# A change to a kernel

A Trainium2 kernel in raw Bass. Each change is traced through the code before it is run; then its result is given, and at the end why.

## The inputs

From the reference program:

~~~python
kernel_name = 'mk_xattn_seq_d1_seqx_r4_f74cc1'
~~~

The reference program's inputs, by name, type and shape:

~~~text
x: float32 [128, 128, 256]
ctx_1024: float32 [128, 128, 256]
mask_BxSxS2_fk0: float32 [128, 128, 128]
L0_xattn_Wq: float32 [256, 256]
L0_xattn_bq: float32 [256]
L0_xattn_Wk: float32 [256, 256]
L0_xattn_bk: float32 [256]
L0_xattn_Wv: float32 [256, 256]
L0_xattn_bv: float32 [256]
L0_xattn_Wo: float32 [256, 256]
L0_xattn_bo: float32 [256]
L0_xattn_Wg: float32 [256, 256]
L0_xattn_bg: float32 [256]
L0_xattn_W1: float32 [1024, 256]
L0_xattn_b1: float32 [1024]
L0_xattn_W2: float32 [256, 1024]
L0_xattn_b2: float32 [256]
L0_xattn_g1: float32 [256]
L0_xattn_be1: float32 [256]
L0_xattn_g2: float32 [256]
L0_xattn_be2: float32 [256]
~~~

## The kernel

This version passes the check below. Parts that the changes do not touch are left out, as marked.

~~~python
from contextlib import ExitStack
import concourse.bass as bass
from concourse import mybir
ALU = mybir.AluOpType
# ... lines 5 to 17 stand in the diff
HIDDEN_TICKS = (1, 3, 5, 8)
# ... lines 19 to 26 stand in the diff
    return not (isinstance(g, int) and g == 0)
def is_at(i, n):
    return isinstance(i, int) and i == n
def head_of(c, h):
    return 8 * (h // 2) + 2 * c + h % 2
def xattn_block(nc, x, memory, mask, wqT, wkT, wvT, woT, wgT, w1T, w2T,
                vectors, rows, identity, out):
    B, S, D = x.shape
    FF = w1T.shape[1]
    H = 16
    HD = D // H
    GB = 2
    GROUPS = B // GB
    ROWS = GB * S
    KT = D // P
    FT = FF // P
    CH = 4
    CPB = H // CH
    CHUNKS = GB * CPB
    HJ = FT // 2
    assert S == P and D == 2 * P and CHUNKS == 8 and HJ == 4
    x_rows = x.rearrange("(g b) s d -> g s b d", b=GB)
    mem_cols = memory.rearrange("(k p) (g r) -> g p k r", p=P, r=ROWS)
    mask_rows = mask.rearrange("(g b) s t -> g s b t", b=GB)
    out_rows = out.rearrange("(g b) s d -> g s b d", b=GB)
    with ExitStack() as ctx:
        def sb(name, shape, dt=F32):
            return ctx.enter_context(nc.sbuf_tensor(name, shape, dt))
        def bank(name):
            return ctx.enter_context(nc.psum_tensor(name, [P, 512], F32))
        def sem(name):
            return ctx.enter_context(nc.semaphore(name))
        ident = sb("ident", [P, P])
        vector_cols, at = {}, 0
        vec = sb("vec", [P, sum(n for _, n in VECTORS)])
# ... lines 62 to 68 stand in the diff
        weights = {}
        for n, cols in (("q", KT * D), ("k", KT * D), ("v", KT * D), ("o", KT * D), ("g", KT * D),
                        ("1", KT * FF), ("2", FT * D)):
            weights[n] = (sb(f"w{n}_hi", [P, cols], F32R), sb(f"w{n}_lo", [P, cols], F32R))
        def tiles(n, k):
            return [w[:, :].rearrange("p (k n) -> p k n", k=k) for w in weights[n]]
        wq, wk, wv, wo, wg = (tiles(n, KT) for n in "qkvog")
# ... lines 76 to 107 stand in the diff
        hid = sb("hid", [P, 2, 2, ROWS])
        hT = [sb("hT_hi", [P, FT, ROWS], F32R), sb("hT_lo", [P, FT, ROWS], F32R)]
        y = sb("y", [P, GB, D])
        score_ps = [bank("score_ps0"), bank("score_ps1")]
        turn_ps = [bank("turn_ps0"), bank("turn_ps1")]
# ... lines 113 to 115 left out
        by_tile = [w[:, :].rearrange("p (k r) -> p k r", k=KT) for w in work]
        value_tiles = value_ps[:, :].rearrange("p (k r) -> p k r", k=KT)
        by_seq = [w[:, :].rearrange("p (b n) -> p b n", b=GB) for w in work]
        vec_loaded, row_loaded, ident_loaded = sem("vec_loaded"), sem("row_loaded"), sem("ident_loaded")
# ... lines 120 to 149 stand in the diff
            if isinstance(i, int):
                return min(max(i + 1, 0), GROUPS), min(max(i - 1, 0), GROUPS)
            return i + 1, i - 1
# ... lines 153 to 165 left out
        SETUP = {"q": (wqT, KT), "k": (wkT, KT), "v": (wvT, KT), "o": (woT, KT), "g": (wgT, KT),
                 "1": (w1T, KT), "2": (w2T, FT)}
        SPLIT_AT = {n: j + 1 for j, n in enumerate(SETUP)}
        SHIFTED = "qkv1"
        SHIFTS_AT = {"q": ffn_ps[:, 0:KT], "k": score_ps[0][:, 0:KT], "v": score_ps[1][:, 0:D],
                     "1": value_ps[:, 0:FT]}
        TERMS = 3
        def raw(name):
# ... lines 174 to 177 left out
            at, n = {"q": (0, 1), "k": (1, 1), "v": (2, 1), "o": (3, 1), "1": (4, 4)}[name]
# ... lines 179 to 181 left out
        def _(sp):
            def load_weight(name):
                src, k = SETUP[name]
                sp.dma_start(raw(name).rearrange("p (k n) -> p k n", k=k),
                             src.rearrange("(k p) n -> p k n", p=P)).then_inc(weight_loaded[name], 16)
            sp.dma_start(x_in[:], x_rows[0]).then_inc(x_loaded, 16)
            sp.dma_start(vec[:], vectors).then_inc(vec_loaded, 16)
            load_weight("q")
            sp.dma_start(ident[:], identity).then_inc(ident_loaded, 16)
            load_weight("k")
            load_weight("v")
            sp.dma_start(row[:].rearrange("p n d -> p (n d)"),
                         rows.rearrange("(a d) -> a d", a=1).broadcast_to([P, 4 * D])
                         ).then_inc(row_loaded, 16)
            sp.dma_start(mask_in[:], mask_rows[0]).then_inc(mask_loaded, 16)
            load_weight("o")
            load_weight("g")
            sp.dma_start(mem_in[:], mem_cols[0]).then_inc(mem_loaded, 16)
            sp.dma_start(x_res[:], x_rows[0]).then_inc(xres_loaded, 16)
            load_weight("1")
            load_weight("2")
            def known(i, low, high):
                return not isinstance(i, int) or low <= i < high
            def iteration(i, norm, front, attn_, out_, ffn):
                if front:
                    sp.wait_ge(q_split, i + 2)
                    for r in range(CPB):
                        if later(i + 1):
                            sp.wait_ge(scores_ready, CHUNKS * i + CPB + r + 1)
                        for j, high_low in enumerate((1, 0, 0)):
                            sp.dma_start(q_stack[32 * j:32 * j + 32, r].bitcast(F32),
                                         q[high_low][32 * r:32 * r + 32].bitcast(F32)
                                         ).then_inc(q_stacked, 16)
# ... lines 215 to 226 stand in the diff
                if known(i, 1, GROUPS):
                    sp.wait_ge(resid_ready, i)
                    sp.dma_start(x_res[:], x_rows[i]).then_inc(xres_loaded, 16)
                if known(i, -1, GROUPS - 2):
                    sp.wait_ge(bias_ready, i + 2)
                    sp.dma_start(mask_in[:], mask_rows[i + 2]).then_inc(mask_loaded, 16)
                if known(i, -2, GROUPS - 3):
                    sp.wait_ge(ln1_ready, i + 3)
                    sp.dma_start(x_in[:], x_rows[i + 3]).then_inc(x_loaded, 16)
                if ffn:
                    sp.wait_ge(y_summed, i - 1)
                    sp.dma_start(out_rows[i - 2], y[:]).then_inc(y_stored, 16)
            run(sp, iteration, ahead=3)
            sp.wait_ge(y_stored, 16 * GROUPS)
        @block.scalar
        def _(act):
            act.wait_ge(vec_loaded, 16)
            act.wait_ge(ident_loaded, 16)
            for k in range(KT):
                last = act.activation(be1w[:, k, :], ident[:], ACT.Identity, bias=be1c[:, k:k + 1],
                                      scale=0.0)
            last.then_inc(be1w_set, 1)
            def split_high(src, dst, ready, count, free, freed, done):
                act.wait_ge(ready, count)
                if freed is not None:
                    act.wait_ge(free, freed)
                act.activation(dst[:], src, ACT.Copy).then_inc(done, 1)
            def exponentials(i, k):
                act.wait_ge(scores_masked, CHUNKS * i + k + 1)
                for h in range(CH):
                    last = act.activation(scores[:, k, h, :], scores[:, k, h, :], ACT.Exp,
                                          bias=row_min[:, k, h:h + 1], scale=-1.0,
                                          accum_out=row_sum[:, k, h:h + 1])
                last.then_inc(exps_ready, 1)
            def copy_turned(g, k):
                act.wait_ge(probs_turned, CHUNKS * g + k + 1)
                if k >= CPB or later(g):
# ... lines 264 to 273 stand in the diff
                                   g if later(g) else None, x_hi)
                    if attn_ and t == EXP_TICKS[0]:
                        exponentials(i, 0)
                    if is_at(i, 2) and t == 0:
                        act.wait_ge(shift_added, 4)
                    if attn_ and t == 7:
                        copy_turned(i, TURN_TICKS.index(t))
                    if ffn and t in RELU_TICKS:
                        g, n = i - 2, RELU_TICKS.index(t)
                        act.wait_ge(hid_ready, HJ * g + n + 1)
                        if n >= 2 or later(g):
                            act.wait_ge(hid_split, HJ * g + n - 1)
                        for j in range(2):
                            last = act.activation(hid[:, n % 2, j, :], ffn_ps[:, j * ROWS:(j + 1) * ROWS],
                                                  ACT.Relu, bias=b1c[:, 2 * n + j:2 * n + j + 1])
                        last.then_inc(hid_relu, 1)
                    if attn_ and t in TURN_TICKS and t != 7:
                        copy_turned(i, TURN_TICKS.index(t))
                    if out_ and t == 12:
                        g = i - 1
                        split_high(by_tile[1], zT[0], z_turned, g + 1, hid_ready,
                                   HJ * g if later(g) else None, z_hi)
                    if front and t == 2:
                        g = i + 1
                        if not later(g):
                            act.wait_ge(shift_added, 2)
                        act.wait_ge(q_ready, g + 1)
                        if later(g):
                            act.wait_ge(q_stacked, 16 * TERMS * CPB * g)
                        for k in range(KT):
                            last = act.activation(q[0][:, k, :], by_tile[1][:, k, :], ACT.Identity,
                                                  bias=bqc[:, k:k + 1])
                        last.then_inc(q_high, 1)
                    if front and t == 3:
# ... lines 308 to 319 stand in the diff
                for n, name in enumerate("og12"):
                    act.wait_ge(weight_loaded[name], 16)
                    if name == "1":
                        act.wait_ge(shift_ready, len(SHIFTED))
                        w = raw("1").rearrange("p (k n) -> p k n", k=KT)
                        for k in range(KT):
                            last = act.activation(w[:, k, :], w[:, k, :], ACT.Copy, scale=g2c[:, k:k + 1])
                        last.then_inc(up_folded, 1)
                        act.wait_ge(up_folded, 1)
                    act.activation(weights[name][0][:], raw(name), ACT.Copy).then_inc(weights_hi, 1)
            run(act, iteration, after_second=high_parts)
        @block.vector
        def _(dve):
# ... lines 333 to 335 left out
            def add_shift(name):
                dst = {"q": bqc, "k": bkc, "v": bvw, "1": b1c}[name]
                dve.wait_ge(shift_ready, SHIFTED.index(name) + 1)
                if name == "v":
                    dve.wait_ge(row_loaded, 16)
                add = dve.tensor_tensor(dst, SHIFTS_AT[name], dst, ALU.add)
                if name != "q":
                    add.then_inc(shift_added, 1)
                    return
                add.then_inc(folded, 1)
                dve.wait_ge(folded, 1)
                dve.tensor_scalar(bqc, bqc, -HD ** -0.5, None, ALU.mult).then_inc(shift_added, 1)
            def low_part(name):
                dve.tensor_tensor(weights[name][1][:], raw(name), weights[name][0][:], ALU.subtract
                                  ).then_inc(split_lo, 1)
            def fold_and_split(name):
                dve.wait_ge(weight_loaded[name], 16)
                add_shift(name)
                view = raw(name).rearrange("p (k n) -> p k n", k=KT)
                for j in range(KT):
                    last = dve.tensor_scalar(view[:, j, :], view[:, j, :], g1c[:, j:j + 1],
                                             -HD ** -0.5 if name == "q" else 1.0, ALU.mult, ALU.mult)
                last.then_inc(folded, 1)
                n = SHIFTED.index(name)
# ... lines 360 to 366 left out
            def low_parts():
                dve.tensor_tensor(bow, bow, bgw, ALU.add).then_inc(rows_summed, 1)
                add_shift("1")
# ... lines 370 to 407 stand in the diff
                    dve.wait_ge(free, g)
                for b in range(GB):
# ... lines 410 to 418 stand in the diff
                    dve.wait_ge(attended, GB * (g - 1) + b + 1)
                for e in range(2):
                    def heads(rows):
                        return rows.rearrange("p (j e d) -> p j e d", e=2, d=HD)[:, :, e, :]
                    last = dve.tensor_tensor(
                        v_pad[:, b].rearrange("p (j e) d -> p j e d", e=2)[:, :, e, HD * e:HD * (e + 1)],
                        heads(by_seq[0][:, b, :]), heads(bvw), ALU.add)
                last.then_inc(values_set, 1)
            def split_low(src, halves, high, count, done):
                dve.wait_ge(high, count)
# ... lines 429 to 436 stand in the diff
                        dve.wait_ge(xres_biased, g + 1)
                        if later(g):
                            dve.wait_ge(resid_biased, g)
# ... lines 440 to 447 stand in the diff
                        g = i - 2
                        dve.wait_ge(down_ready, g + 1)
                        dve.wait_ge(resid_biased, g + 1)
                        if later(g):
                            dve.wait_ge(y_stored, 16 * g)
                        dve.tensor_tensor(y[:], ffn_ps[:, :].rearrange("p (b n) -> p b n", b=GB),
                                          resid_b2[:], ALU.add).then_inc(y_summed, 1)
                    if attn_ and t < CHUNKS:
                        b = t // CPB
                        if t == 0:
                            dve.wait_ge(bias_ready, i + 1)
                        if later(i):
                            dve.wait_ge(probs_turned, CHUNKS * (i - 1) + t + 1)
                        dve.wait_ge(scores_ready, CHUNKS * i + t + 1)
                        dve.memset(carrier[:, t:t + 1], 0.0)
                        for h in range(CH):
                            last = dve.tensor_tensor_reduce(
                                out=scores[:, t, h, :], in0=score_ps[t % 2][:, h * S:(h + 1) * S],
                                in1=mask_bias[:, b, :], scale=1.0, scalar=HIGHEST, op0=ALU.add,
                                op1=ALU.min, accum_out=row_min[:, t, h:h + 1])
# ... lines 468 to 512 stand in the diff
                        g = i + 1
                        dve.wait_ge(q_high, g + 1)
                        for k in range(KT):
                            last = dve.scalar_tensor_tensor(
                                out=q[1][:, k, :], in0=by_tile[1][:, k, :], scalar=bqc[:, k:k + 1],
                                in1=q[0][:, k, :], op0=ALU.add, op1=ALU.subtract)
# ... lines 519 to 539 stand in the diff
                        if later(i + 1):
                            dve.wait_ge(scores_masked, CHUNKS * (i + 1))
                        dve.wait_ge(mask_loaded, 16 * (i + 2))
                        dve.tensor_scalar(mask_bias[:], mask_in[:], 1.0, -MASKED, ALU.subtract, ALU.mult
                                          ).then_inc(bias_ready, 1)
                    if is_at(i, -2) and t == 10:
                        fold_and_split("q")
                    if norm and t == 10:
                        layer_norm_apply(i + 2, x_in, mv1, rstd1, ln1_rstd, xhat, x_turned, ln1_ready)
# ... lines 549 to 600 stand in the diff
                            pool.wait_ge(y_summed, g)
                        pool.tensor_tensor(resid_b2[:], resid[:],
                                           b2w[:, :].unsqueeze(1).broadcast_to([P, GB, D]),
                                           ALU.add).then_inc(resid_biased, 1)
            run(pool, iteration)
        @block.tensor
        def _(pe):
            def shift_product(name):
                k = KT
                src, shift = SETUP[name][0], (be2c if name == "1" else be1c)
# ... lines 611 to 618 left out
                else:
                    for m in range(src.shape[1] // P):
# ... lines 621 to 634 left out
            def seq(b):
                return slice(b * S, (b + 1) * S)
            def turn(dst, src):
                for k in range(KT):
                    for b in range(GB):
                        last = pe.transpose(dst[:, k, seq(b)], src[:, b, k * P:(k + 1) * P], ident[:])
                return last
            def up(i, t):
                g, n = i - 2, UP_TICKS.index(t)
                if is_at(i, 2) and n == 0:
                    pe.wait_ge(split_lo, SPLIT_AT["2"])
                if n == 0:
                    pe.wait_ge(z_split, g + 1)
                    if later(g):
                        pe.wait_ge(y_summed, g)
                else:
                    pe.wait_ge(hid_relu, HJ * g + n)
                for j in range(2):
                    f = 2 * n + j
                    last = product(ffn_ps[:, j * ROWS:(j + 1) * ROWS],
                                   [(cut(w1, ALL, k, slice(f * P, (f + 1) * P)), cut(zT, ALL, k))
                                    for k in range(KT)])
                last.then_inc(hid_ready, 1)
            def scores_of(i, n):
                b, c = divmod(n, CPB)
# ... lines 660 to 666 stand in the diff
                    last = pe.matmul(score_ps[n % 2][:, k * 2 * S:(k + 1) * 2 * S],
                                     q_stack[:, c, k, seq(b)],
                                     k_stack[:, c, GB * k + b].rearrange("p e s -> p (e s)"),
# ... lines 670 to 687 stand in the diff
                            h = 2 * k + e
                            last = pe.matmul(value_tiles[32 * c:32 * (c + 1), k, seq(b)],
                                             v_pad[:, b, head_of(c, h), :],
                                             probs[:, c, h * S:(h + 1) * S], start=(e == 0), stop=(e == 1),
                                             skip_group_check=True)
                last.then_inc(attended, 1)
            def iteration(i, norm, front, attn_, out_, ffn):
                fronts, outs = stages_before(i)
                for t in range(TICKS):
                    if attn_ and t == 0:
                        scores_of(i, 0)
                        scores_of(i, 1)
                    if attn_ and t in SCORE_TICKS:
                        scores_of(i, SCORE_TICKS[t])
                    if attn_ and t == 9:
                        values_of(i, 0)
                    if attn_ and t in TURN_TICKS:
# ... lines 705 to 710 stand in the diff
                            pe.wait_ge(z_split, outs)
                        turn(by_tile[1], xhat).then_inc(x_turned, 1)
                    if ffn and t in UP_TICKS:
                        up(i, t)
                    if attn_ and t == 1:
                        scores_of(i, 2)
                    if out_ and t == 1:
                        values_of(i - 1, 1)
                    if front and t in (1, 3):
# ... lines 720 to 724 left out
                        if is_at(i, -1):
                            pe.wait_ge(split_lo, SPLIT_AT["qk"[which]])
                        for m in range(KT):
                            last = product(by_tile[1 - which][:, m, :],
                                           [(cut((wq, wk)[which], ALL, k, slice(m * P, (m + 1) * P)),
                                             cut(xT, ALL, k)) for k in range(KT)])
                        last.then_inc((q_ready, k_ready)[which], 1)
                    if out_ and t in (5, 6):
                        b = t - 5
                        if is_at(i, 1) and b == 0:
                            pe.wait_ge(split_lo, SPLIT_AT["g"])
                        if b == 0:
                            pe.wait_ge(attnT_split, i)
# ... lines 738 to 741 left out
                            pe.wait_ge(mem_split, i)
                        last = product(by_seq[1][:, b, :],
                                       [(cut(attnT, ALL, k, seq(b)), cut(wo, ALL, k)) for k in range(KT)]
                                       + [(cut(memT, ALL, k, seq(b)), cut(wg, ALL, k)) for k in range(KT)])
                        if b == GB - 1:
                            last.then_inc(proj_ready, 1)
# ... lines 748 to 754 stand in the diff
                        last.then_inc(v_ready, 1)
                    if out_ and t == 12:
                        pe.wait_ge(ln2_ready, i)
                        pe.wait_ge(resid_ready, i)
                        turn(by_tile[1], xhat2).then_inc(z_turned, 1)
                    if ffn and t in DOWN_TICKS:
                        g, part = i - 2, DOWN_TICKS.index(t)
                        if part == 0:
                            pe.wait_ge(hid_relu, HJ * g + HJ)
                        pe.wait_ge(hid_split, HJ * g + part + 1)
                        for f in range(2 * part, 2 * part + 2):
                            for b in range(GB):
                                last = product(ffn_ps[:, b * D:(b + 1) * D],
                                               [(cut(hT, ALL, f, seq(b)), cut(w2, ALL, f))],
                                               start=(f == 0 and b == 0), stop=(f == FT - 1),
                                               skip_group_check=True)
                        if part == HJ - 1:
                            last.then_inc(down_ready, 1)
# ... lines 773 to 776 left out
            pe.wait_ge(zeros_set, 2)
# ... lines 778 to 806 left out
~~~

## The check

Each version is built for the chip and then run in the instruction-level simulator with its race detector on. The run must end, and the outputs must be finite and agree with the reference within bounds. A version can fail by a data race, a semaphore race, a deadlock, NaN or inf, wrong values, a read of memory that it has not written, or a refusal by the build. The simulator fills memory that was never written with NaN and refuses most reads of bytes that still belong to an earlier tile. The race detector takes semaphore waits and drains, with what follows from them, as order. Queue order serves between TensorE's matmuls and transposes, except in the row-tile case below; on another engine it does not order a compute instruction's write after an earlier compute instruction's read, whatever the distance. It also counts as data races, when nothing orders them, two engines on one PSUM bank and 32-partition quadrant, reads included; two matmuls from different row tiles of one tiling mode into one bank and quadrant; and two Pool instructions in which different Q7 cores both read or both write the same 16 partitions, the cores being counted from each operand's start partition. A wait on an engine's compute instruction covers its earlier compute instructions. Most reads of SBUF or PSUM bytes last written under another tensor's name are refused, padding included.

## Change 1, to the kernel above

~~~diff
--- before.py
+++ after.py
@@ -5,13 +5,10 @@
 ACT = mybir.ActivationFunctionType
 F32 = mybir.dt.float32
 F32R = mybir.dt.float32r
-I32 = mybir.dt.int32
 P = 128
 EPS = 1e-5
 MASKED = 1e9
 HIGHEST = 3.0e38
-RSQRT_SEED = float(0x5F3759DF)
-NEWTON_STEPS = 3
 TICKS = 13
 SCORE_TICKS = {2: 3, 3: 4, 5: 5, 6: 6, 7: 7}
 UP_TICKS = (0, 2, 4, 7)
@@ -19,8 +16,7 @@
 RELU_TICKS = (0, 3, 5, 7)
 DOWN_TICKS = (9, 10, 11, 12)
 EXP_TICKS = (0, 1, 2, 3, 5, 6, 7, 9)
-INVERT_TICKS = (1, 2, 3, 5, 5, 7, 7, 9)
-NORM_TICKS = (1, 2, 3, 5, 6, 7, 8, 9)
+INVERT_TICKS = (5, 9)
 TURN_TICKS = (3, 4, 5, 7, 9, 10, 12)
 VECTORS = (("g1", 2), ("be1", 2), ("g2", 2), ("be2", 2), ("bq", 2), ("bk", 2), ("b1", 8), ("even_odd", 2))
 def later(g):
@@ -62,7 +58,7 @@
         for name, n in VECTORS:
             vector_cols[name] = vec[:, at:at + n]
             at += n
-        g1c, be1c, g2c, be2c, bqc, bkc, b1c, par = (vector_cols[name] for name, _ in VECTORS)
+        g1c, be1c, g2c, be2c, bqc, bkc, b1c = (vector_cols[name] for name, _ in VECTORS[:-1])
         row = sb("row", [P, 4, D])
         bvw, bow, bgw, b2w = (row[:, n, :] for n in range(4))
         be1w = sb("be1w", [P, KT, P])
@@ -76,32 +72,32 @@
         w1, w2 = tiles("1", KT), tiles("2", FT)
         x_in = sb("x_in", [P, GB, D])
         stats1, mv1 = sb("stats1", [P, GB, 6]), sb("mv1", [P, GB, 2])
-        var1, half1 = sb("var1", [P, GB]), sb("half1", [P, GB], I32)
+        var1, var2 = sb("var1", [P, GB]), sb("var2", [P, GB])
         xhat = sb("xhat", [P, GB, D])
         xT = [sb("xT_hi", [P, KT, ROWS], F32R), sb("xT_lo", [P, KT, ROWS], F32R)]
         q = [sb("q_hi", [P, KT, ROWS], F32R), sb("q_lo", [P, KT, ROWS], F32R)]
-        k_full = sb("k_full", [P, KT * GB, S])
-        kk = [sb("k_hi", [P, KT * GB, 2, S], F32R), sb("k_lo", [P, KT * GB, 2, S], F32R)]
+        kk = [sb("k_hi", [P, KT, ROWS], F32R), sb("k_lo", [P, KT, ROWS], F32R)]
         q_stack = sb("q_stack", [P, CPB, KT, ROWS], F32R)
         k_stack = sb("k_stack", [P, CPB, KT * GB, 2, S], F32R)
         v_pad = sb("v_pad", [P, GB, H, 2 * HD])
         mask_in, mask_bias = sb("mask_in", [P, GB, S]), sb("mask_bias", [P, GB, S])
         scores = sb("scores", [P, CHUNKS, CH, S])
         row_min = sb("row_min", [P, CHUNKS, CH])
-        row_sum, sum_inv = sb("row_sum", [P, CHUNKS, CH]), sb("sum_inv", [P, CHUNKS, CH])
+        row_sum, sum_inv = sb("row_sum", [P, CHUNKS, CH]), sb("sum_inv", [P, GB, KT, CPB, 2])
+        inv_rows = sb("inv_rows", [P, GB, KT, P])
         carrier = sb("carrier", [P, CHUNKS])
         probs = sb("probs", [P, CPB, CH * S])
+        inv = sb("inv", [P, KT, ROWS])
+        attn = sb("attn", [P, KT, ROWS])
         attnT = [sb("attnT_hi", [P, KT, ROWS], F32R), sb("attnT_lo", [P, KT, ROWS], F32R)]
         mem_in = sb("mem_in", [P, KT, ROWS])
         memT = [sb("memT_hi", [P, KT, ROWS], F32R), sb("memT_lo", [P, KT, ROWS], F32R)]
         x_res = sb("x_res", [P, GB, D])
         resid = sb("resid", [P, GB, D])
         stats2, mv2 = sb("stats2", [P, GB, 6]), sb("mv2", [P, GB, 2])
-        var2, half2 = sb("var2", [P, GB]), sb("half2", [P, GB], I32)
         rstd1, rstd2 = sb("rstd1", [P, GB]), sb("rstd2", [P, GB])
-        nhalf1, nhalf2 = sb("nhalf1", [P, GB]), sb("nhalf2", [P, GB])
-        newton1, newton2 = sb("newton1", [P, GB]), sb("newton2", [P, GB])
-        c1_5 = sb("c1_5", [P, GB])
+        one = sb("one", [P, H])
+        eps, minus_half = sb("eps", [P, GB]), sb("minus_half", [P, GB])
         xhat2 = sb("xhat2", [P, GB, D])
         zT = [sb("zT_hi", [P, KT, ROWS], F32R), sb("zT_lo", [P, KT, ROWS], F32R)]
         resid_b2 = sb("resid_b2", [P, GB, D])
@@ -120,30 +116,31 @@
         weight_loaded = {n: sem(f"w{n}_loaded") for n in "qkvog12"}
         folded, up_folded = sem("folded"), sem("up_folded")
         split_hi, weights_hi, split_lo = sem("split_hi"), sem("weights_hi"), sem("split_lo")
-        rows_summed, c1_5_set = sem("rows_summed"), sem("c1_5_set")
+        rows_summed, constants_set = sem("rows_summed"), sem("constants_set")
         shift_ready, shift_added = sem("shift_ready"), sem("shift_added")
         pads_set, be1w_set = sem("pads_set"), sem("be1w_set")
         x_loaded, mem_loaded, mask_loaded = sem("x_loaded"), sem("mem_loaded"), sem("mask_loaded")
         xres_loaded, y_stored = sem("xres_loaded"), sem("y_stored")
-        ln1_stats, ln1_mean, ln1_var, ln1_half, ln1_seed, ln1_ready = (
-            sem(f"ln1_{n}") for n in ("stats", "mean", "var", "half", "seed", "ready"))
+        ln1_stats, ln1_mean, ln1_var, ln1_rstd, ln1_ready = (
+            sem(f"ln1_{n}") for n in ("stats", "mean", "var", "rstd", "ready"))
         x_turned, x_hi, x_split = sem("x_turned"), sem("x_hi"), sem("x_split")
         q_ready, q_high, q_split = sem("q_ready"), sem("q_high"), sem("q_split")
-        k_ready, k_copied, k_high, k_split = sem("k_ready"), sem("k_copied"), sem("k_high"), sem("k_split")
+        k_ready, k_high, k_split = sem("k_ready"), sem("k_high"), sem("k_split")
         zeros_set = sem("zeros_set")
         q_stacked, k_stacked = sem("q_stacked"), [sem(f"k_stacked{r}") for r in range(CPB)]
         v_ready, values_set, bias_ready = sem("v_ready"), sem("values_set"), sem("bias_ready")
         scores_ready, scores_masked = sem("scores_ready"), sem("scores_masked")
-        exps_ready, sums_inverted, probs_normed = sem("exps_ready"), sem("sums_inverted"), sem("probs_normed")
+        exps_ready, sums_inverted = sem("exps_ready"), sem("sums_inverted")
+        inv_spread = sem("inv_spread")
+        inv_turned, inv_copied, attn_ready = sem("inv_turned"), sem("inv_copied"), sem("attn_ready")
         probs_turned, probs_copied = sem("probs_turned"), sem("probs_copied")
         attended = sem("attended")
         attnT_hi, attnT_split = sem("s_attnT_hi"), sem("attnT_split")
         mem_hi, mem_split = sem("mem_hi"), sem("mem_split")
         proj_ready, xres_biased, resid_ready = sem("proj_ready"), sem("xres_biased"), sem("resid_ready")
-        ln2_stats, ln2_mean, ln2_var, ln2_half, ln2_seed, ln2_ready = (
-            sem(f"ln2_{n}") for n in ("stats", "mean", "var", "half", "seed", "ready"))
+        ln2_stats, ln2_mean, ln2_var, ln2_rstd, ln2_ready = (
+            sem(f"ln2_{n}") for n in ("stats", "mean", "var", "rstd", "ready"))
         z_turned, z_hi, z_split = sem("z_turned"), sem("z_hi"), sem("z_split")
-        ln1_step, ln1_rstd, ln2_step, ln2_rstd = (sem(n) for n in ("ln1_step", "ln1_rstd", "ln2_step", "ln2_rstd"))
         hid_ready, hid_relu, hid_hi, hid_split = (sem(f"s_hid_{n}") for n in ("ready", "relu", "hi", "split"))
         down_ready, resid_biased, y_summed = sem("down_ready"), sem("resid_biased"), sem("y_summed")
         def stages_before(i):
@@ -215,12 +212,17 @@
                     if known(i, 1, GROUPS):
                         sp.wait_ge(mem_split, i)
                         sp.dma_start(mem_in[:], mem_cols[i]).then_inc(mem_loaded, 16)
+                    if is_at(i, -1):
+                        sp.wait_ge(zeros_set, 2)
                     sp.wait_ge(k_split, i + 2)
                     for r in range(CPB):
-                        for j, high_low in enumerate((0, 1, 0)):
-                            sp.dma_start(k_stack[32 * j:32 * j + 32, r].bitcast(F32),
-                                         kk[high_low][32 * r:32 * r + 32].bitcast(F32)
-                                         ).then_inc(k_stacked[r], 16)
+                        for e in range(2):
+                            at = 32 * r + HD * e
+                            for j, high_low in enumerate((0, 1, 0)):
+                                to = 32 * j + HD * e
+                                sp.dma_start(k_stack[to:to + HD, r, :, e, :].bitcast(F32),
+                                             kk[high_low][at:at + HD].rearrange("p k (b s) -> p (k b) s", b=GB)
+                                             .bitcast(F32)).then_inc(k_stacked[r], 16)
                 if is_at(i, GROUPS - 1):
                     sp.wait_ge(mem_split, i)
                     sp.dma_start(mem_in[:], mem_cols[i]).then_inc(mem_loaded, 16)
@@ -264,10 +266,22 @@
                     act.wait_ge(attended, GB * g + k // CPB)
                 act.activation(probs[:, k % CPB, :], turn_ps[k % 2][:, :], ACT.Copy
                                ).then_inc(probs_copied, 1)
+            def copy_inverses(g):
+                act.wait_ge(inv_turned, g + 1)
+                if later(g):
+                    act.wait_ge(attn_ready, g)
+                act.activation(inv[:].rearrange("p k r -> p (k r)"), turn_ps[0][:, :], ACT.Copy
+                               ).then_inc(inv_copied, 1)
             def iteration(i, norm, front, attn_, out_, ffn):
                 for t in range(TICKS):
                     if out_ and t == 0:
                         copy_turned(i - 1, CHUNKS - 1)
+                    if out_ and t == 1:
+                        copy_inverses(i - 1)
+                    if out_ and t == 4:
+                        g = i - 1
+                        split_high(attn[:], attnT[0], attn_ready, g + 1, proj_ready,
+                                   g if later(g) else None, attnT_hi)
                     if front and t == 0:
                         g = i + 1
                         split_high(by_tile[1], xT[0], x_turned, g + 1, v_ready,
@@ -308,12 +322,11 @@
                         g = i + 1
                         act.wait_ge(k_ready, g + 1)
                         if later(g):
-                            act.wait_ge(k_split, g)
+                            act.wait_ge(scores_ready, CHUNKS * i + CPB)
                         for k in range(KT):
-                            last = act.activation(
-                                k_full[:, GB * k:GB * (k + 1), :].rearrange("p b s -> p (b s)"),
-                                by_tile[0][:, k, :], ACT.Identity, bias=bkc[:, k:k + 1])
-                        last.then_inc(k_copied, 1)
+                            last = act.activation(kk[0][:, k, :], by_tile[0][:, k, :], ACT.Identity,
+                                                  bias=bkc[:, k:k + 1])
+                        last.then_inc(k_high, 1)
                     if attn_ and t in EXP_TICKS[1:]:
                         exponentials(i, EXP_TICKS.index(t))
             def high_parts():
@@ -370,38 +383,17 @@
                 for n, name in enumerate("og12"):
                     dve.wait_ge(weights_hi, n + 1)
                     low_part(name)
-            def layer_norm_stats(g, src, stats, mv, var, nhalf, half, rstd, sems):
-                stats_done, mean_done, var_done, half_done, seed_done = sems
+            def layer_norm_stats(g, src, stats, mv, rstd_done, stats_done, mean_done):
                 for b in range(GB):
                     last = dve.bn_stats(stats[:, b, :], src[:, b, :])
                 last.then_inc(stats_done, 1)
                 dve.wait_ge(pads_set, 1)
                 dve.wait_ge(stats_done, g + 1)
+                if later(g):
+                    dve.wait_ge(rstd_done, g)
                 for b in range(GB):
                     last = dve.bn_aggr(mv[:, b, :], stats[:, b, :])
                 last.then_inc(mean_done, 1)
-                dve.wait_ge(mean_done, g + 1)
-                dve.tensor_scalar(var[:], mv[:, :, 1], EPS, None, ALU.add).then_inc(var_done, 1)
-                dve.tensor_scalar(nhalf[:], mv[:, :, 1], EPS, -0.5, ALU.add, ALU.mult)
-                dve.wait_ge(var_done, g + 1)
-                dve.tensor_scalar(half[:], var[:].bitcast(I32), 1, None, ALU.logical_shift_right
-                                  ).then_inc(half_done, 1)
-                dve.wait_ge(half_done, g + 1)
-                dve.tensor_scalar(rstd[:].bitcast(I32), half[:], -1.0, RSQRT_SEED, ALU.mult, ALU.add
-                                  ).then_inc(seed_done, 1)
-            def inverse_root(g):
-                dve.wait_ge(ln2_seed, g + 1)
-                steps = (3 * NEWTON_STEPS - 1) * g
-                for n in range(NEWTON_STEPS):
-                    if n:
-                        dve.wait_ge(ln2_step, steps + 3 * n)
-                    dve.tensor_tensor(newton2[:], rstd2[:], rstd2[:], ALU.mult).then_inc(ln2_step, 1)
-                    dve.wait_ge(ln2_step, steps + 3 * n + 1)
-                    dve.tensor_tensor(newton2[:], newton2[:], nhalf2[:], ALU.mult).then_inc(ln2_step, 1)
-                    dve.wait_ge(ln2_step, steps + 3 * n + 2)
-                    last = dve.scalar_tensor_tensor(out=rstd2[:], in0=newton2[:], scalar=1.5, in1=rstd2[:],
-                                                    op0=ALU.add, op1=ALU.mult)
-                    last.then_inc(ln2_step if n < NEWTON_STEPS - 1 else ln2_rstd, 1)
             def layer_norm_apply(g, src, mv, rstd, rstd_done, dst, free, done):
                 dve.wait_ge(rstd_done, g + 1)
                 if later(g):
@@ -410,9 +402,12 @@
                     last = dve.tensor_scalar(dst[:, b, :], src[:, b, :], mv[:, b, 0:1],
                                              rstd[:, b:b + 1], ALU.subtract, ALU.mult)
                 last.then_inc(done, 1)
-            def invert_sums(i, k):
-                dve.wait_ge(exps_ready, CHUNKS * i + k + 1)
-                dve.reciprocal(sum_inv[:, k, :], row_sum[:, k, :]).then_inc(sums_inverted, 1)
+            def invert_sums(i, b):
+                dve.wait_ge(exps_ready, CHUNKS * i + CPB * (b + 1))
+                if later(i):
+                    dve.wait_ge(inv_spread, GB * (i - 1) + b + 1)
+                dve.reciprocal(sum_inv[:, b], row_sum[:, CPB * b:CPB * (b + 1), :]
+                               .rearrange("p c (k e) -> p k c e", k=KT)).then_inc(sums_inverted, 1)
             def set_values(g, b):
                 dve.wait_ge(v_ready, g + 1)
                 if later(g):
@@ -429,8 +424,6 @@
                 dve.tensor_tensor(halves[1][:], src, halves[0][:], ALU.subtract).then_inc(done, 1)
             def iteration(i, norm, front, attn_, out_, ffn):
                 for t in range(TICKS):
-                    if attn_ and t == 7:
-                        invert_sums(i, INVERT_TICKS.index(t))
                     if out_ and t == 7:
                         g = i - 1
                         dve.wait_ge(proj_ready, g + 1)
@@ -440,8 +433,7 @@
                         dve.tensor_tensor(resid[:], by_seq[1], x_res[:], ALU.add
                                           ).then_inc(resid_ready, 1)
                         dve.wait_ge(resid_ready, i)
-                        layer_norm_stats(i - 1, resid, stats2, mv2, var2, nhalf2, half2, rstd2,
-                                         (ln2_stats, ln2_mean, ln2_var, ln2_half, ln2_seed))
+                        layer_norm_stats(i - 1, resid, stats2, mv2, ln2_rstd, ln2_stats, ln2_mean)
                     if out_ and t == 12:
                         split_low(by_tile[1], zT, z_hi, i, z_split)
                     if ffn and t == 12:
@@ -468,45 +460,28 @@
                         last.then_inc(scores_masked, 1)
                     if front and t == 0:
                         split_low(by_tile[1], xT, x_hi, i + 2, x_split)
-                    if out_ and t == 1:
-                        g = i - 1
-                        dve.wait_ge(mem_loaded, 16 * (g + 1))
-                        if later(g):
-                            dve.wait_ge(proj_ready, g)
-                        dve.tensor_copy(memT[0][:], mem_in[:]).then_inc(mem_hi, 1)
-                        split_low(mem_in[:], memT, mem_hi, g + 1, mem_split)
                     if attn_ and t == 1:
                         set_values(i, 1)
-                    if attn_:
-                        for k in range(CHUNKS):
-                            if t == INVERT_TICKS[k] and k not in (4, 5):
-                                invert_sums(i, k)
+                    if attn_ and t in INVERT_TICKS:
+                        invert_sums(i, INVERT_TICKS.index(t))
                     if norm and t == 5:
                         dve.wait_ge(x_loaded, 16 * (i + 3))
-                        layer_norm_stats(i + 2, x_in, stats1, mv1, var1, nhalf1, half1, rstd1,
-                                         (ln1_stats, ln1_mean, ln1_var, ln1_half, ln1_seed))
+                        layer_norm_stats(i + 2, x_in, stats1, mv1, ln1_rstd, ln1_stats, ln1_mean)
                     if out_ and t == 8:
-                        inverse_root(i - 1)
                         layer_norm_apply(i - 1, resid, mv2, rstd2, ln2_rstd, xhat2, z_turned, ln2_ready)
                     if out_ and t == 2:
                         g = i - 1
                         dve.wait_ge(attended, GB * (g + 1))
+                        dve.wait_ge(inv_copied, g + 1)
                         if later(g):
-                            dve.wait_ge(proj_ready, g)
-                        dve.tensor_copy(attnT[0][:], value_tiles).then_inc(attnT_hi, 1)
-                        split_low(value_tiles, attnT, attnT_hi, g + 1, attnT_split)
+                            dve.wait_ge(attnT_split, g)
+                        dve.tensor_tensor(attn[:], value_tiles, inv[:], ALU.mult).then_inc(attn_ready, 1)
                     if ffn and t in HIDDEN_TICKS:
                         g, n = i - 2, HIDDEN_TICKS.index(t)
                         dve.wait_ge(hid_relu, HJ * g + n + 1)
                         if n == 0 and later(g):
                             dve.wait_ge(down_ready, g)
                         dve.tensor_copy(hT[0][:, 2 * n:2 * n + 2, :], hid[:, n % 2]).then_inc(hid_hi, 1)
-                        if n == HJ - 1:
-                            dve.wait_ge(hid_hi, HJ * (g + 1))
-                            dve.wait_ge(hid_split, HJ * g + n)
-                            dve.tensor_tensor(hT[1][:, 2 * n:2 * n + 2, :], hid[:, n % 2],
-                                              hT[0][:, 2 * n:2 * n + 2, :], ALU.subtract
-                                              ).then_inc(hid_split, 1)
                     if is_at(i, -1) and t == 3:
                         dve.wait_ge(shift_added, 3)
                     if front and t == 3:
@@ -519,21 +494,12 @@
                         last.then_inc(q_split, 1)
                     if front and t == 5:
                         g = i + 1
-                        dve.wait_ge(k_copied, g + 1)
-                        if later(g):
-                            dve.wait_ge(scores_ready, CHUNKS * i + CPB)
-                        for e in range(2):
-                            last = dve.tensor_scalar(kk[0][:, :, e, :], k_full[:], par[:, e:e + 1], None,
-                                                     ALU.mult)
-                        last.then_inc(k_high, 1)
                         dve.wait_ge(k_high, g + 1)
-                        for e in range(2):
+                        for k in range(KT):
                             last = dve.scalar_tensor_tensor(
-                                out=kk[1][:, :, e, :], in0=k_full[:], scalar=par[:, e:e + 1],
-                                in1=kk[0][:, :, e, :], op0=ALU.mult, op1=ALU.subtract)
+                                out=kk[1][:, k, :], in0=by_tile[0][:, k, :], scalar=bkc[:, k:k + 1],
+                                in1=kk[0][:, k, :], op0=ALU.add, op1=ALU.subtract)
                         last.then_inc(k_split, 1)
-                    if attn_ and t == INVERT_TICKS[4]:
-                        invert_sums(i, 4)
                     if front and t == 10:
                         set_values(i + 1, 0)
                     if front and t == 9:
@@ -549,52 +515,70 @@
             run(dve, iteration, after_first=keys_and_values, after_second=low_parts)
         @block.gpsimd
         def _(pool):
-            pool.memset(c1_5[:], 1.5).then_inc(c1_5_set, 1)
-            pool.wait_ge(c1_5_set, 1)
+            pool.memset(eps[:], EPS).then_inc(constants_set, 1)
+            pool.memset(minus_half[:], -0.5).then_inc(constants_set, 1)
+            pool.memset(one[:], 1.0).then_inc(constants_set, 1)
+            pool.wait_ge(constants_set, 3)
             pool.memset(q_stack[96:P].rearrange("p r k n -> p (r k n)").bitcast(F32), 0.0
                         ).then_inc(zeros_set, 1)
             pool.wait_ge(zeros_set, 1)
-            pool.memset(k_stack[96:P].rearrange("p r k e s -> p (r k e s)").bitcast(F32), 0.0
+            pool.memset(k_stack[:].rearrange("p r k e s -> p (r k e s)").bitcast(F32), 0.0
                         ).then_inc(zeros_set, 1)
             pool.wait_ge(zeros_set, 2)
-            def inverse_root(g):
-                pool.wait_ge(ln1_seed, g + 1)
-                steps = (4 * NEWTON_STEPS - 1) * g
-                for n in range(NEWTON_STEPS):
-                    if n:
-                        pool.wait_ge(ln1_step, steps + 4 * n)
-                    pool.tensor_tensor(newton1[:], rstd1[:], rstd1[:], ALU.mult).then_inc(ln1_step, 1)
-                    pool.wait_ge(ln1_step, steps + 4 * n + 1)
-                    pool.tensor_tensor(newton1[:], newton1[:], nhalf1[:], ALU.mult).then_inc(ln1_step, 1)
-                    pool.wait_ge(ln1_step, steps + 4 * n + 2)
-                    pool.tensor_tensor(newton1[:], newton1[:], c1_5[:], ALU.add).then_inc(ln1_step, 1)
-                    pool.wait_ge(ln1_step, steps + 4 * n + 3)
-                    last = pool.tensor_tensor(rstd1[:], rstd1[:], newton1[:], ALU.mult)
-                    last.then_inc(ln1_step if n < NEWTON_STEPS - 1 else ln1_rstd, 1)
+            def inverse_root(g, mv, var, rstd, mean_done, var_done, ready, done):
+                pool.wait_ge(mean_done, g + 1)
+                if later(g):
+                    pool.wait_ge(ready, g)
+                pool.tensor_tensor(var[:], mv[:, :, 1], eps[:], ALU.add).then_inc(var_done, 1)
+                pool.wait_ge(var_done, g + 1)
+                pool.tensor_tensor(rstd[:], var[:], minus_half[:], ALU.pow).then_inc(done, 1)
+            def spread_inverses(g, b):
+                pool.wait_ge(sums_inverted, GB * g + b + 1)
+                if later(g):
+                    pool.wait_ge(inv_turned, g)
+                pool.tensor_tensor(inv_rows[:, b].rearrange("p k (h d) -> p (k h) d", d=HD),
+                                   sum_inv[:, b].rearrange("p k c e -> p (k c e)").unsqueeze(2)
+                                   .broadcast_to([P, H, HD]),
+                                   one[:, :].unsqueeze(2).broadcast_to([P, H, HD]), ALU.mult
+                                   ).then_inc(inv_spread, 1)
+            def split_low(src, halves, high, count, done):
+                pool.wait_ge(high, count)
+                pool.tensor_tensor(halves[1], src, halves[0], ALU.subtract).then_inc(done, 1)
             def iteration(i, norm, front, attn_, out_, ffn):
                 for t in range(TICKS):
-                    if attn_ and t in NORM_TICKS:
-                        k = NORM_TICKS.index(t)
-                        pool.wait_ge(sums_inverted, CHUNKS * i + k + 1)
-                        pool.tensor_tensor(scores[:, k], scores[:, k],
-                                           sum_inv[:, k, :].unsqueeze(2).broadcast_to([P, CH, S]),
-                                           ALU.mult).then_inc(probs_normed, 1)
-                    if ffn and t in HIDDEN_TICKS[:HJ - 1]:
+                    if ffn and t in HIDDEN_TICKS:
                         g, n = i - 2, HIDDEN_TICKS.index(t)
-                        pool.wait_ge(hid_hi, HJ * g + n + 1)
-                        pool.tensor_tensor(hT[1][:, 2 * n:2 * n + 2, :], hid[:, n % 2],
-                                           hT[0][:, 2 * n:2 * n + 2, :], ALU.subtract
-                                           ).then_inc(hid_split, 1)
+                        if n == 0 and later(g):
+                            pool.wait_ge(down_ready, g)
+                        split_low(hid[:, n % 2], [h[:, 2 * n:2 * n + 2, :] for h in hT], hid_hi,
+                                  HJ * g + n + 1, hid_split)
+                    if attn_ and t == 6:
+                        spread_inverses(i, 0)
+                    if attn_ and t == 10:
+                        spread_inverses(i, 1)
+                    if out_ and t == 2:
+                        g = i - 1
+                        pool.wait_ge(mem_loaded, 16 * (g + 1))
+                        if later(g):
+                            pool.wait_ge(proj_ready, g)
+                        pool.tensor_tensor(memT[0][:], mem_in[:],
+                                           one[:, 0:1].unsqueeze(2).broadcast_to([P, KT, ROWS]), ALU.mult
+                                           ).then_inc(mem_hi, 1)
+                        split_low(mem_in[:], [m[:] for m in memT], mem_hi, g + 1, mem_split)
+                    if out_ and t == 4:
+                        split_low(attn[:], [a[:] for a in attnT], attnT_hi, i, attnT_split)
+                    if out_ and t == 7:
+                        inverse_root(i - 1, mv2, var2, rstd2, ln2_mean, ln2_var, ln2_ready, ln2_rstd)
                     if norm and t == 8:
-                        inverse_root(i + 2)
-                    if out_ and t == 4:
+                        inverse_root(i + 2, mv1, var1, rstd1, ln1_mean, ln1_var, ln1_ready, ln1_rstd)
+                    if out_ and t == 6:
                         if is_at(i, 1):
                             pool.wait_ge(rows_summed, 1)
                         pool.wait_ge(xres_loaded, 16 * i)
                         pool.tensor_tensor(x_res[:], x_res[:],
                                            bow[:, :].unsqueeze(1).broadcast_to([P, GB, D]),
                                            ALU.add).then_inc(xres_biased, 1)
-                    if ffn and t == 2:
+                    if ffn and t == 0:
                         g = i - 2
                         pool.wait_ge(resid_ready, g + 1)
                         if later(g):
@@ -660,7 +644,7 @@
                 if b == 0:
                     if c == 0:
                         pe.wait_ge(q_stacked, 16 * TERMS * CPB * (i + 1))
-                    pe.wait_ge(k_stacked[c], 16 * TERMS * (i + 1))
+                    pe.wait_ge(k_stacked[c], 16 * 2 * TERMS * (i + 1))
                 if n >= 2 or later(i):
                     pe.wait_ge(scores_masked, CHUNKS * i + n - 1)
                 for k in range(KT):
@@ -670,18 +654,28 @@
                                      start=True, stop=True)
                 last.then_inc(scores_ready, 1)
             def turn_chunk(g, k):
-                pe.wait_ge(probs_normed, CHUNKS * g + k + 1)
+                pe.wait_ge(exps_ready, CHUNKS * g + k + 1)
+                if k == 0 and later(g):
+                    pe.wait_ge(inv_copied, g)
                 if k >= 2 or later(g):
                     pe.wait_ge(probs_copied, CHUNKS * g + k - 1)
                 for h in range(CH):
                     last = pe.transpose(turn_ps[k % 2][:, h * S:(h + 1) * S], scores[:, k, h, :],
                                         ident[:])
                 last.then_inc(probs_turned, 1)
+            def turn_inverses(g):
+                pe.wait_ge(inv_spread, GB * (g + 1))
+                pe.wait_ge(probs_copied, CHUNKS * g + CHUNKS - 1)
+                for k in range(KT):
+                    for b in range(GB):
+                        last = pe.transpose(turn_ps[0][:, k * ROWS + b * S:k * ROWS + (b + 1) * S],
+                                            inv_rows[:, b, k, :], ident[:])
+                last.then_inc(inv_turned, 1)
             def values_of(g, b):
                 pe.wait_ge(probs_copied, CHUNKS * g + CPB * (b + 1))
                 pe.wait_ge(values_set, GB * g + b + 1)
                 if b == 0 and later(g):
-                    pe.wait_ge(attnT_split, g)
+                    pe.wait_ge(attn_ready, g)
                 for k in range(KT):
                     for e in range(2):
                         for c in range(CPB):
@@ -705,6 +699,7 @@
                         turn_chunk(i, TURN_TICKS.index(t))
                     if out_ and t == 0:
                         turn_chunk(i - 1, CHUNKS - 1)
+                        turn_inverses(i - 1)
                     if front and t == 0:
                         pe.wait_ge(ln1_ready, i + 2)
                         if not isinstance(i, int) or outs > 0:
@@ -748,7 +743,7 @@
                     if front and t == 8:
                         if is_at(i, -1):
                             pe.wait_ge(split_lo, SPLIT_AT["v"])
-                        pe.wait_ge(k_copied, i + 2)
+                        pe.wait_ge(k_split, i + 2)
                         for b in range(GB):
                             last = product(by_seq[0][:, b, :],
                                            [(cut(xT, ALL, k, seq(b)), cut(wv, ALL, k)) for k in range(KT)])
~~~

### Trace

1. Hunks in order.
- Constants: the Newton names go; INVERT_TICKS becomes (5, 9); NORM_TICKS goes.
- `par` is no longer unpacked. Buffers: var2, a smaller `kk` [P, KT, ROWS], `sum_inv` [P, GB, KT, CPB, 2], `inv_rows`, `inv`, `attn`, `one`, `eps` and `minus_half` come; k_full and the half, nhalf and newton tiles go.
- Semaphores: `constants_set`, `inv_spread`, `inv_turned`, `inv_copied` and `attn_ready` come; `probs_normed` and `k_copied` go.
- SP: k_stack is loaded by 6 DMAs per r, after `zeros_set` 2.
- Activation: `copy_inverses`, the attnT high part, and K written straight to kk[0].
- Vector: layer norm stops at bn_aggr; reciprocal per b; attn = values * inv; K low part from PSUM.
- Pool: pow, spread, low parts, memT.
- Tensor: k_stacked count, `turn_inverses`, waits.

2. Layout of k_stack. Per r and e the source is partitions 32r+16e to +16 (HD=16), and the destination is 32j+16e, with slot e of [KT*GB, 2, S]. The complementary half (parity e rows, other slot) must be zero; Pool's memset of the whole k_stack supplies it. The SP line `sp.wait_ge(zeros_set, 2)` at i=-1 orders the memset before the first DMA. The rows 96 to 127 stay zero. Source shape [16, KT*GB, S] equals destination [16, 4, S] after `"p k (b s) -> p (k b) s"`; (k b) merges because stride k = ROWS = GB*S. Six DMAs of 16 give 96 = `16 * 2 * TERMS`. Closed.

3. Are k_stack rewrites guarded against older matmul reads? The DMAs for iteration i wait `k_split` i+2. K low runs after kk[0], whose Activation write waits `scores_ready, CHUNKS * i + CPB`, meaning group i's b=0 chunks only. b=1 chunks (n=4..7) of group i read `k_stack[:, c, GB*k+1]`. So what holds row r's DMAs until chunk CPB+r is done? The q loop in the same SP pass waits `scores_ready, CHUNKS*i + CPB + r + 1` for every r up to 3, hence 8i+8 before any k DMA. Closed; and the k_split wait follows.

4. kk[0] overwritten while earlier k DMAs still read? Those DMAs raise k_stacked[c], which PE waits for before chunks c=0..3 of b=0; scores_ready 8i+4 implies all four full counts. Activation waits for that. The Vector's kk[1] write waits k_high, which follows it. Closed. The first trip has no predecessor.

5. K from PSUM. Activation at t=3 reads by_tile[0] after k_ready; `bkc` must be complete. The removed version also read bkc in Activation; lines at t=3 are unchanged in that part, and shift_added for q is awaited at t=2 (`shift_added, 2`) where q increments once and k once, so bkc is covered. Vector reads bkc after its own add: `dve.wait_ge(shift_added, 3)` at i=-1. Vector's read of by_tile[0] follows k_high, so it is not concurrent with Activation's. PE's next write of by_tile[0] is V at t=8, now behind `k_split, i + 2`. scalar_tensor_tensor has one PSUM input. Closed.

6. Layer norm. bn_aggr writes mv; Pool reads mv[:, :, 1] after mean_done g+1. WAR: bn_aggr waits `rstd_done, g`, whose pow follows var_done. layer_norm_apply(g-1) earlier on Vector reads mv[:, b, 0:1]; is bn_aggr's overwrite ordered after it? For ln1, done increments ln1_ready; Vector's own queue gives no order for write after read. For g at i=g-2, t=5: between apply(g-1) at i-1, t=10 and stats, x_loaded 16*(i+3) was awaited; SP issued that DMA only after ln1_ready i+3 = g+1, with DMA of x_rows[i+3] in pass i loading group i+3. In iteration i, group g=i+2 needs x_loaded 16(i+3), whose DMA waited ln1_ready g. Closed for ln1. For ln2: resid(g) is written at t=7, and proj_ready g+1 was awaited; PE's path passes z_turned(g-1), since at t=12 PE waits `ln2_ready, i` before turning, and proj of the next trip is later on PE. ln2_ready g therefore precedes. Closed.

7. Pool rstd writes: pow writes rstd after `ready, g` (apply g-1 done) before var. With g=0 no wait. var's add rewrites var: the pow of g-1 is covered through ready. Pool pow on fp32 with immediate-free tensor_tensor operands: var positive, so finite. The Trainium skill does not say whether pow is a Pool ALU op; nothing printed refuses it. `pads_set` covers Pool's other sets; eps and minus_half are awaited by `constants_set, 3`.
Scratch x_in: apply waits rstd_done g+1, Pool at t=8, Vector apply at t=10. Fine.

8. Does removing Vector's normalisation break chunk timing? scores[:, k] is written by Activation exp; PE turn_chunk waits exps_ready. Vector rewrites scores at i+1 after `probs_turned, 8(i-1)+t+1`. row_min rewriting by Vector is read by exp: covered, as probs_turned follows exps_ready. row_sum: exp(i, k) rewrites row_sum while Vector's reciprocal(i-1, b) read it. Activation waits scores_masked 8i+k+1, incremented by Vector after its reciprocal of the previous trip; a wait on an engine's compute instruction covers its earlier compute instructions. Reciprocal i-1, b=1 at t=9 precedes trip i's t=0. Closed.

9. Do exps_ready 8i+4 and 8i+8 exist by INVERT ticks without a cycle? EXP_TICKS index 3 is t=3, index 7 is t=9. Vector at t=5 waits exp 3, needing masked 4 (Vector t=3). At t=9 it waits exp 7, masked at t=7. Activation before exp(7) at t=9: copy_turned at t=7, t=9 needs probs_turned for k=4, fed by PE at t=9 after... PE order at t=9 is values_of(i, 0), needing probs_copied 8i+4 (k=3, Activation t=7) and values_set b=0, then turn chunk 4. Those do not need Vector t=9. set_values(i, 1) at Vector t=1 waits attended GB*(i-1)+2, which is values_of(i-1, 1) at PE t=1, needing probs_copied of chunk 7 at Activation t=0. Fine.

10. New chain at trip i, out. PE t=0: turn_chunk 7, turn_inverses waiting inv_spread 2g+2 (Pool t=10 of the previous trip, sums_inverted from Vector t=9) and probs_copied 8g+7 (chunk 6, turn_ps[0], Activation t=12). Chunk 6 was TURN index 6, so it was issued. Activation t=1 copies inverses. Vector t=2 multiplies after attended 2(g+1) and inv_copied. Activation t=4 attnT hi; Pool t=4 low; PE t=5 attnT_split i. Vector t=1 no longer waits anything later. Pool t=2 waits mem_loaded and mem_hi from itself. Activation t=4 comes before front's t=3? Front t=3 and exps are earlier. Exp t=3 needs Vector masked t=3, after Vector t=2: fine. Acyclic.

11. Does turn_ps[0] stay safe? Next write is turn_chunk(g+1, 0) at k=0, waiting inv_copied g+1. Index: `k == 0 and later(g)`: `inv_copied, g`, for group g means g copies, i.e. groups 0..g-1. turn_chunk 0 for trip i is at t=3, and inv_copied of i-1 is at t=1. k=2, 4 follow. Closed. inv_rows layout: [p, b, k, 128], columns (h d) with 8 heads ordered c, e and 16 each, so the transpose puts 32c+16e+d at the partition, tile k, sequence b. Values land at partitions 32c, with pairs e in 2*HD columns, tile k: scores h = 2k+e. sum_inv rearranges `"p c (k e) -> p k c e"`, matching.

12. Pool operand shapes: `inv_rows[:, b]` [P, KT, 128] viewed as (k h) d = 16 by 16; sum_inv "p k c e -> p (k c e)" 16, broadcast; `one` [P, 16] broadcast. Legal, SBUF only. WAR: `inv_turned, g` before rewriting. sum_inv rewriting by reciprocal waits inv_spread 2(i-1)+b+1. inv rewriting waits attn_ready g. attn rewriting by Vector waits attnT_split g (Pool, after attnT_hi). Activation's read is covered transitively.

13. attnT[0] write waits proj_ready g; attnT[1] by Pool follows attnT_hi. memT likewise waits proj_ready; memT[1] follows. mem_in reload waits mem_split. value PSUM: values_of(b=0) waits attn_ready g, the only remaining reader in the iterations. value_ps also has b=1 written by PE at t=1 with b=0 earlier, no reader then.

14. Hidden lows: Pool writes hT[1] after hid_hi; n=0 waits down_ready. hid_split counts come in order. Activation's hid overwrite waits hid_split 4g+n-1, and Vector read precedes by hid_hi. Vector's own hT[0] writes touch separate columns. For ffn tick 8: Pool t=8 before `norm` root. Pool ffn t=1 depends on Vector t=1; resid_b2 moved to t=0: waits resid_ready g+1 and y_summed g, past events. x_res moved to t=6, before Vector t=7 resid. Pool t=7 waits ln2_mean from Vector t=7: Vector t=7 needs xres_biased only. Pool t=6 spread(i, 0) waits Vector t=5. Pool t=8 hidden waits hid_hi Vector t=8, where apply precedes it, needing ln2_rstd from Pool t=7. Closed. Vector's t=12 y add waits resid_biased, done.

15. Pool consecutive instructions with different cores: two 16-partition conflicts arise only when start partitions differ. The memset of q_stack[96:P] counts its cores from partition 96, the new k_stack from 0; `zeros_set` 1 sits between, and `constants_set, 3` before both. memT[0] to the low part waits mem_hi. Later ops all start at 0.

16. Precision: memT[0] is F32R output of a multiply by 1.0, rounding as the copy did; the low parts restore it. Unnormalised exps stay in (0,1] with sum at least 1, as row_min is the maximum of negated scores. A fully masked row also gives exp(0) at its best key. The value product times the inverse is finite.

17. Forecast: every chain closes. The riskiest access is the rewriting of k_stack's b=1 slots, closed by SP's waits on `scores_ready, CHUNKS * i + CPB + r + 1`. Remaining doubt lies in Pool's `ALU.pow` and the unseen lines. A pass is expected.

Verdict before the run: it passes the check (chance of passing: 80 in 100).

### Result

The version passed the check. It also gave the right result on a Trainium2 chip.

## Why change 1 passed

A near version failed with a semaphore race:

~~~text
SemaphoreRace: PE (I-2357) waits for semaphore $142 k_stacked0 >= 48, which can be met by SP (I-82) (incremented it to 16), SP (I-83) (incremented it to 32), SP (I-84) (incremented it to 48) and also by SP (I-85) (incremented it to 64), SP (I-86) (incremented it to 80), SP (I-87) (incremented it to 96): on hardware the wait may pass after either.
~~~

From that version to this one:

~~~diff
--- before.py
+++ after.py
@@ -213,4 +213,6 @@
                         sp.wait_ge(mem_split, i)
                         sp.dma_start(mem_in[:], mem_cols[i]).then_inc(mem_loaded, 16)
+                    if is_at(i, -1):
+                        sp.wait_ge(zeros_set, 2)
                     sp.wait_ge(k_split, i + 2)
                     for r in range(CPB):
@@ -566,5 +568,5 @@
                     if out_ and t == 4:
                         split_low(attn[:], [a[:] for a in attnT], attnT_hi, i, attnT_split)
-                    if out_ and t == 8:
+                    if out_ and t == 7:
                         inverse_root(i - 1, mv2, var2, rstd2, ln2_mean, ln2_var, ln2_ready, ln2_rstd)
                     if norm and t == 8:
@@ -643,5 +645,5 @@
                     if c == 0:
                         pe.wait_ge(q_stacked, 16 * TERMS * CPB * (i + 1))
-                    pe.wait_ge(k_stacked[c], 16 * TERMS * (i + 1))
+                    pe.wait_ge(k_stacked[c], 16 * 2 * TERMS * (i + 1))
                 if n >= 2 or later(i):
                     pe.wait_ge(scores_masked, CHUNKS * i + n - 1)
~~~

The likeliest place to break is the count on `k_stacked[c]`. Change 1 issues six copies per r, `for e in range(2)` times three terms, each with `.then_inc(k_stacked[r], 16)`, so one group adds 6 × 16 = 96. The passing version waits for `16 * 2 * TERMS * (i + 1)`: 96 at i=0, 192 at i=1, always a whole group.

Groups cannot mix: SP issues the next group's copies only after `scores_ready, CHUNKS * i + CPB + r + 1` for r up to 3, that is 8i+8. PE reaches that count only after waiting for all 96(i+1) on each `k_stacked[c]`.

The near version kept `16 * TERMS * (i + 1)`, 48 at i=0. Its message names six SP increments, 16 to 96, able to meet that wait. The copies finish independently, so 48 does not say which copies, if any, have fully landed, and PE could read `k_stack` slots still zero or in flight. The Trainium skill's page on DMA states the rule: only the full count shows that the data landed, and DMAs in flight on one semaphore can fill each other's count. The message agrees. The bad read itself was not run on a chip.

The trace in hindsight. Step 2 decided it: `96 = 16 * 2 * TERMS`; step 3's 8i+8 keeps groups apart.

False steps:
- Step 1: `var2` does not come with the change; the old kernel had it and the diff moves its line.
- Step 6: "SP issued that DMA only after ln1_ready i+3". The awaited load of group g=i+2 was issued after i+2 = g, as the step's next sentence says.
- Step 7: "`pads_set` covers Pool's other sets". No Pool line raises `pads_set`; Pool's memsets raise `constants_set` and `zeros_set`.
- Step 8: "Vector's normalisation". The removed multiply of `scores` by `sum_inv` ran on Pool. The rewrite after `probs_turned` 8(i-1)+t+1 belongs to trip i, not i+1.
- Step 14: "Vector t=7 needs xres_biased only". It also waits for `proj_ready`, and for `resid_biased` when `later(g)`. `proj_ready` comes from PE t=6, fed by Pool t=2 and t=4, so no cycle.
- Step 16: "the maximum of negated scores". `op1=ALU.min` makes it the minimum. "(0,1]": a masked term may underflow to 0.

Step 7 left Pool's `ALU.pow` open; the pass and the chip run settle it. Step 17's doubt about unseen lines is settled for these runs.

To carry over. When a change splits one DMA into several on one semaphore, recount the increments per round and check that every wait asks for the whole round and that the next round's increments come after that wait or after the increments that it counted.
